# A change to a kernel

A Trainium2 kernel in raw Bass. Each change is traced through the code before it is run; then its result is given, and at the end why.

## The inputs

From the reference program:

~~~python
kernel_name = 'mk_seq_preln_d1_jaxref_r8_1f655e'
_drawn_inputs = setup_inputs
def setup_inputs(seed: int=0):
    np.random.seed(seed)
    _w = jnp.asarray
    def _L0_attn_setup():
        import jax, jax.numpy as jnp
        import numpy as np
        B, T, D, H = (4, 256, 128, 16)
        HD = D // H
        EPS = 1e-05
        NEG = 10000000000.0
        key = jax.random.key(seed)
        k1, k2, k3 = jax.random.split(key, 3)
        return {'target': jax.random.normal(k1, (B, T, D), dtype=jnp.float32), 'w_qkv': jax.random.normal(k2, (D, 3 * D), dtype=jnp.float32) * 0.02, 'w_proj': jax.random.normal(k3, (D, D), dtype=jnp.float32) * (0.02 / np.sqrt(24.0)), 'b_proj': jnp.zeros((D,), dtype=jnp.float32), 'ln_gamma': jnp.ones((D,), dtype=jnp.float32), 'ln_beta': jnp.zeros((D,), dtype=jnp.float32)}
    _L0_attn_in = _L0_attn_setup()
    def _L0_ffn_setup():
        import jax, jax.numpy as jnp
        import numpy as np
        D_MODEL = 128
        D_HIDDEN = 512
        NUM_BANKS = 16
        NUM_SELECTED = 2
        key = jax.random.key(seed)
        ks = jax.random.split(key, 7)
        s = 0.02
        return {'tensor': jax.random.normal(ks[0], (4, 128, D_MODEL), dtype=jnp.float32), 'Wr': jax.random.normal(ks[1], (D_MODEL, NUM_BANKS), dtype=jnp.float32) * s, 'br': jnp.zeros((NUM_BANKS,), dtype=jnp.float32), 'W1': jax.random.normal(ks[2], (NUM_BANKS, D_MODEL, D_HIDDEN), dtype=jnp.float32) * s, 'b1': jnp.zeros((NUM_BANKS, D_HIDDEN), dtype=jnp.float32), 'W2': jax.random.normal(ks[3], (NUM_BANKS, D_HIDDEN, D_MODEL), dtype=jnp.float32) * s, 'b2': jnp.zeros((NUM_BANKS, D_MODEL), dtype=jnp.float32)}
    _L0_ffn_in = _L0_ffn_setup()
    _d = {'L0_attn_target': _L0_attn_in['target'], 'L0_attn_w_qkv': _L0_attn_in['w_qkv'], 'L0_attn_w_proj': _L0_attn_in['w_proj'], 'L0_attn_b_proj': _L0_attn_in['b_proj'], 'L0_attn_ln_gamma': _L0_attn_in['ln_gamma'], 'L0_attn_ln_beta': _L0_attn_in['ln_beta'], 'L0_ffn_Wr': _L0_ffn_in['Wr'], 'L0_ffn_br': _L0_ffn_in['br'], 'L0_ffn_W1': _L0_ffn_in['W1'], 'L0_ffn_b1': _L0_ffn_in['b1'], 'L0_ffn_W2': _L0_ffn_in['W2'], 'L0_ffn_b2': _L0_ffn_in['b2']}
    _x0 = _d['L0_attn_target']
    _d['L0_attn_target'] = jax.random.normal(jax.random.fold_in(jax.random.key(seed), 1), (8, 512, 128), dtype=_x0.dtype)
    del _x0
    return _d
def setup_inputs(seed=0):
    import zlib
    import numpy as np
    out = dict(_drawn_inputs(seed))
    spreads = {'L0_attn_b_proj': (0.0, 0.1),
     'L0_attn_ln_gamma': (1.0, 0.2),
     'L0_attn_ln_beta': (0.0, 0.1),
     'L0_ffn_br': (0.0, 0.8),
     'L0_ffn_b1': (0.0, 0.8),
     'L0_ffn_b2': (0.0, 0.8)}
    factors = {'L0_attn_w_qkv': 8.0,
     'L0_attn_w_proj': 8.0,
     'L0_ffn_Wr': 7.653,
     'L0_ffn_W1': 8.0,
     'L0_ffn_W2': 8.0}
    for name, (base, spread) in spreads.items():
        noise = np.random.default_rng([zlib.crc32(name.encode()), seed]).standard_normal(out[name].shape)
        drawn = base * np.exp(spread * noise) if base else spread * noise
        out[name] = jnp.asarray(drawn.astype(out[name].dtype))
    for name, factor in factors.items():
        out[name] = (out[name] * factor).astype(out[name].dtype)
    return out
~~~

## The kernel

This version passes the check below. Parts that the changes do not touch are left out, as marked.

~~~python
from contextlib import ExitStack
import concourse.bass as bass
from concourse import mybir
F32 = mybir.dt.float32
BF16 = mybir.dt.bfloat16
I32 = mybir.dt.int32
U32 = mybir.dt.uint32
ALU = mybir.AluOpType
ACT = mybir.ActivationFunctionType
AX = mybir.AxisListType
P = 128
EPS = 1e-5
# ... lines 13 to 20 left out
EXTRA = {
# ... lines 22 to 33 left out
    (2, 3): [("SCATTER0", -2)],
    (2, 4): [("LN2N", -1), ("KOUT", 2), ("SCATTER1", -2)],
    (2, 5): [("X1", -1), ("STA", 2)],
# ... lines 37 to 47 stand in the diff
    E, _, HID = w1.shape
    H, HD, G = 16, D // 16, 4
    HH = H // 2
    NT = T // P
    NS = H // G
    ROWS = T * B + P
    TILES = (2 * B * T + E * (P - 1)) // P
    TILES += TILES % 2
    HC = HID // P
    RW = D + 2
    KQ = 9 * HD
    MROW = 96
    SCALE = float(HD) ** -0.5
    assert D == P and NT == 4 and NS == 4 and B % 2 == 0
    routed = nc.dram_tensor("routed_rows", [E * ROWS + P, RW], F32).ap()
# ... lines 63 to 67 left out
    with ctx:
        def sb(name, shape, dt=F32):
            return ctx.enter_context(nc.sbuf_tensor(name, shape, dt))
        def sem(name):
            return ctx.enter_context(nc.semaphore(name))
# ... lines 73 to 75 left out
        before = sb("before", [P, P], BF16)
# ... lines 77 to 84 left out
        w_raw = sb("w_raw", [P, 3 * D])
        wq_p = sb("wq_p", [P, D])
        wk_p = sb("wk_p", [P, D])
        wp = sb("wp", [P, D])
        wr = sb("wr", [P, E])
        brb = sb("brb", [P, E])
# ... lines 91 to 99 stand in the diff
        parts = [sb(f"parts{i}", [P, 3, T], BF16) for i in range(2)]
        resid = sb("resid", [P, T])
        qs = sb("qs", [P, 2, H, T], BF16)
        ks = sb("ks", [P, 2, H, T], BF16)
# ... lines 104 to 113 left out
        xr = sb("xr", [P, NT, D])
        xnr = sb("xnr", [P, NT, D])
# ... lines 116 to 124 left out
        rows = [[sb(f"rows{i}{c}", [P, NT, RW]) for c in range(2)] for i in range(2)]
# ... lines 126 to 146 left out
        nt_f = sb("nt_f", [P, E])
        cum3 = sb("cum3", [P, E, E])
        cum = sb("cum", [P, E])
# ... lines 150 to 162 stand in the diff
        ydest = [sb(f"ydest{i}", [P, 1], U32) for i in range(2)]
        w2s = qs[:, :, :, :].rearrange("p a h t -> p (a h t)").bitcast(F32).rearrange("p (e c m) -> p e c m", e=E, c=HC)
        b2b = pr[:, 0:E * D].rearrange("p (e m) -> p e m", e=E)
        fin = ks[:, :, :, :].rearrange("p a h t -> p (a h t)").bitcast(F32).rearrange("p (n i c d) -> p n i c d", n=B, i=NT, c=2)
        OFF = [0, G * 512, G * 896, G * 1152]
        QN = [T - P * k for k in range(NT)]
        prob_of = [pr[:, OFF[k]:OFF[k] + G * QN[k]].rearrange("p (h q) -> p h q", h=G) for k in range(NT)]
        pU = ctx.enter_context(nc.psum_tensor("pU", [P, 2, 2, 512], F32))
        pS = ctx.enter_context(nc.psum_tensor("pS", [P, 2, 512], F32))
        pO = ctx.enter_context(nc.psum_tensor("pO", [P, 512], F32))
        pM = ctx.enter_context(nc.psum_tensor("pM", [P, 512], F32))
# ... lines 174 to 180 stand in the diff
        s_w1 = sem("w1_in")
        s_w2 = sem("w2_in")
        s_wperm = sem("q_k_weights_ordered")
        s_b1 = sem("b1_turned")
        s_x = [sem(f"x_in{i}") for i in range(2)]
        s_stat = [sem(f"ln{k}_stats") for k in range(3)]
        s_mv = [sem(f"ln{k}_mean_var") for k in range(3)]
        s_coef = [sem(f"ln{k}_coef") for k in range(3)]
        s_norm = [sem(f"ln{k}_normed") for k in range(3)]
# ... lines 190 to 199 left out
        s_qout = sem("q_parts_out")
        s_kout = sem("k_parts_out")
# ... lines 202 to 209 left out
        s_mr = [sem(f"maxima_in_stack{i}") for i in range(2)]
        s_s = sem("bank_scores")
# ... lines 212 to 227 left out
        s_r = sem("router_product")
        s_lg = sem("router_steps")
        s_le = sem("router_exp")
        s_cp = sem("prefix_product")
        s_cs = sem("place_steps")
# ... lines 233 to 245 stand in the diff
        s_y = sem("y_product")
        s_yb = sem("y_bias")
        s_yi = sem("y_rows_known")
        s_yg = sem("y_gated")
        s_ys = [sem(f"y_stored{i}") for i in range(2)]
        s_fin = [sem(f"results_in{i}") for i in range(B)]
# ... lines 252 to 254 left out
        def due(n):
            return max(n, 0) if isinstance(n, int) else n
        def held(eng, n):
            if isinstance(n, int):
                return due(n)
            n = eng.to_reg(n)
            eng.wait_ge(s_const, 1)
            return n
# ... lines 263 to 287 left out
                            do(name, i, g)
                    elif has(0):
                        do(name, i, g)
# ... lines 291 to 309 stand in the diff
                                 q_parts[q, i, half][None, :, :].to_broadcast([3, HD, HH * T])).then_inc(s_st[half], 16)
# ... lines 311 to 322 stand in the diff
                        sp.wait_ge(s_norm[0], held(sp, n + 1))
                        sp.dma_start(xn_store[n].rearrange("(i p) d -> p i d", p=P), xn[:, :, :]).then_inc(s_xout, 16)
                    elif name == "RELOAD":
# ... lines 326 to 328 left out
                        sp.dma_start(xr[:, :, :], x_in[n].rearrange("(i p) d -> p i d", p=P)).then_inc(s_re, 16)
                        sp.dma_start(xnr[:, :, :], xn_store[n].rearrange("(i p) d -> p i d", p=P)).then_inc(s_re, 16)
                    elif name == "QOUT":
# ... lines 332 to 334 left out
                        sp.dma_start(q_parts[pb].rearrange("i g d (h t) -> (g d h) i t", t=T), parts[0][:, :, :]).then_inc(s_qout, 16)
                    elif name == "KOUT":
                        n = b + k
                        sp.wait_ge(s_lo, held(sp, 2 * n + 2))
                        for half in range(2):
                            sp.dma_start(k_parts[pb, half].rearrange("j d (h t) -> (d h) j t", t=T),
                                         parts[1][64 * half:64 * half + 64, :, :]).then_inc(s_kout, 16)
# ... lines 342 to 345 left out
                    elif name == "M":
                        n1 = 4 * b + (4 + g - 1)
                        q, gm = (g - 1) % 2, (g - 1) % 4
                        pq = (pb + 1) % 2 if g else pb
                        sp.wait_ge(s_nmT, held(sp, n1 + 1))
                        if not isinstance(b, int) or n1 >= 2:
                            sp.wait_ge(s_mr[q], held(sp, 8 * (n1 - q)))
                        sp.dma_start(qs[MROW:MROW + 3, pq, G * gm:G * gm + G, :], nmT[q][:, :]).then_inc(s_mr[q], 16)
                    elif name == "STORE1":
                        n = b + k
                        sp.wait_ge(s_x1, held(sp, 2 * n + 2))
                        sp.dma_start(x1[:, 4 * n:4 * n + 4, :] if isinstance(n, int) else x1[:, bass.ds(4 * n, 4), :],
# ... lines 358 to 375 stand in the diff
                sp.wait_ge(s_sc[q], held(sp, 16 * 2 * NT * B // 2))
            sp.wait_ge(s_pad, held(sp, 16 * (E + 1)))
            sp.wait_ge(s_tb, TB_END)
            def load_rows(t, q):
                if not isinstance(t, int) or t >= XG:
                    sp.wait_ge(s_yg, held(sp, t - XG + 1))
                    sp.wait_ge(s_yi, held(sp, t - XG + 1))
                at = sp.value_load(table[0:1, 1, t:t + 1] if isinstance(t, int) else table[0:1, 1, bass.ds(t, 1)],
                                   min_val=0, max_val=E * ROWS)
                sp.dma_start(xg[q][:, :], routed[bass.ds(at, P), :]).then_inc(s_g[q], 16)
            for t in range(XG):
# ... lines 387 to 390 left out
            for q in range(2):
                sp.wait_ge(s_ys[q], held(sp, 16 * TILES // 2))
# ... lines 393 to 398 left out
            sp.wait_ge(s_out, 16 * B)
        @block.gpsimd
        def _(pool):
# ... lines 402 to 408 left out
            pool.iota(iota_i[:, E:2 * E], pattern=[[ROWS, E]], base=0, channel_multiplier=0).then_inc(s_pc, 1)
            pool.iota(iota_i[:, 2 * E:2 * E + NT], pattern=[[2 * P, NT]], base=0, channel_multiplier=2).then_inc(s_pc, 1)
            pool.iota(iota_i[:, 3 * E:3 * E + 1], pattern=[[0, 1]], base=0, channel_multiplier=1).then_inc(s_pc, 1)
            pool.memset(pad_rows[:, 0:D], 0.0).then_inc(s_pc, 1)
            pool.memset(pad_rows[:, D:D + 1], float(SKIP)).then_inc(s_pc, 1)
            pool.memset(pad_rows[:, D + 1:D + 2], 0.0).then_inc(s_pc, 1)
# ... lines 415 to 431 left out
            def step(b, pb, has):
                def do(name, k, g):
# ... lines 434 to 450 left out
                    elif name in ("Q2", "K2"):
                        n, c = b + k, int(name == "K2")
                        pool.wait_ge(s_mid, held(pool, 2 * n + c + 1))
                        pool.tensor_tensor(parts[c][:, 2, :], resid[:, :], parts[c][:, 1, :], ALU.subtract).then_inc(s_lo, 1)
                    elif name in ("LN1C", "LN2C", "LN3C"):
                        n, j = b + k, int(name[2]) - 1
                        pool.wait_ge(s_mv[j], held(pool, n + 1))
                        pool.wait_ge(s_norm[j], held(pool, n))
                        pool.tensor_scalar(veps[:, j, :], mv[:, j, :, 1], EPS, None, ALU.add).then_inc(s_coef[j], 1)
                        pool.wait_ge(s_coef[j], held(pool, 4 * n + 1))
                        pool.tensor_tensor(rstd[:, j, :], veps[:, j, :], neg_half[:, :], ALU.pow).then_inc(s_coef[j], 1)
                        pool.wait_ge(s_coef[j], held(pool, 4 * n + 2))
# ... lines 463 to 468 stand in the diff
                        pool.tensor_tensor(xnr[:, :, :], xnr[:, :, :], bprojb[:, None, :].to_broadcast([P, NT, D]), ALU.add).then_inc(s_xb, 1)
                        pool.tensor_tensor(xr[:, :, :], xr[:, :, :], betab[:, None, :].to_broadcast([P, NT, D]), ALU.add).then_inc(s_xb, 1)
                    elif name == "X1":
                        n = b + k
                        pool.wait_ge(s_norm[1], held(pool, n + 1))
                        pool.tensor_tensor(z[:, :, :], z[:, :, :], gammab[:, None, :].to_broadcast([P, NT, D]), ALU.mult).then_inc(s_x1, 1)
                        pool.wait_ge(s_x1, held(pool, 2 * n + 1))
                        pool.wait_ge(s_xb, held(pool, 2 * n + 2))
                        pool.wait_ge(s_norm[2], held(pool, n))
                        pool.wait_ge(s_x1d, held(pool, 16 * n))
                        pool.tensor_tensor(x1w[:, :, :], z[:, :, :], xr[:, :, :], ALU.add).then_inc(s_x1, 1)
                    elif name.startswith("SCATTER"):
                        n, q = b + k, pb
                        pool.wait_ge(s_cs, held(pool, CS * n + 6))
                        pool.wait_ge(s_row, held(pool, n + 1))
                        i, c = divmod(int(name[-1]), 2)
# ... lines 485 to 490 stand in the diff
                pool.wait_ge(s_yg, held(pool, t + 1))
                pool.wait_ge(s_yi, held(pool, t + 1))
                pool.indirect_dma_start(results[:, :], bass.IndirectOffsetOnAxis(ap=ydest[q][:, 0:1], axis=0), yg[q][:, :], None,
                                        bounds_check=2 * B * T - 1, oob_is_err=False).then_inc(s_ys[q], 16)
            with pool.Fori(0, TILES, 2) as t:
                store(t, 0)
# ... lines 497 to 510 stand in the diff
                        slot, i = 4 * b + g, k
                        kb, h = ([(0, j) for j in range(4)] + [(1, j) for j in range(4)] + [(2, 0), (2, 2), (3, 0)])[i]
                        nh = [1, 1, 2, 4][kb]
                        if h == 0:
                            act.wait_ge(s_pv, due(4 * slot - 3 + kb))
                        act.wait_ge(s_s, 11 * slot + i + 1)
                        act.activation(prob_of[kb][:, h:h + nh, :],
                                       pS[:, (g + i) % 2, 0:nh * QN[kb]].rearrange("p (h q) -> p h q", h=nh),
                                       ACT.Exp, scale=SCALE).then_inc(s_e, 1)
                    elif name == "OE":
                        slot = 4 * b + (g - 1)
                        act.wait_ge(s_pv, 4 * slot + 4)
                        act.wait_ge(s_nt, due(slot))
                        act.copy(oT[:, :], pO[:, :]).then_inc(s_oT, 1)
                    elif name == "M":
                        n1, q = 4 * b + (4 + g - 1), (g - 1) % 2
                        act.wait_ge(s_mt, n1 + 1)
                        act.wait_ge(s_mr[q], due(8 * (n1 - q)))
                        act.copy(nmT[q][:, :], pMb[0:3 * G, 0:T]).then_inc(s_nmT, 1)
                    elif name == "X":
                        act.wait_ge(s_xt, n + 1)
                        act.wait_ge(s_vmm, due(n - 1))
                        act.copy(xnT[pb][:, :], pM[:, :]).then_inc(s_xnT, 1)
# ... lines 534 to 540 stand in the diff
                        act.wait_ge(s_res, 2 * n + c + 1)
                        act.copy(parts[c][:, 1, :], resid[:, :]).then_inc(s_mid, 1)
                    elif name == "V":
                        q = (pb + 1) % 2
                        act.wait_ge(s_vmm, n + 1)
                        act.wait_ge(s_pv, due(16 * (n - 1)))
                        act.copy(va[q][:, :, :, 0:HD], pM[:, :].rearrange("p (i h d) -> p i h d", i=NT, h=H)).then_inc(s_v, 1)
                    elif name == "LN1N":
                        act.wait_ge(s_xt, due(n))
                        act.wait_ge(s_xout, due(16 * n))
                        norm(0, n, xn, xin[pb])
                    elif name == "LN2N":
# ... lines 553 to 559 stand in the diff
                    elif name == "A":
                        act.wait_ge(s_at, n + 1)
                        act.wait_ge(s_pj, due(n))
# ... lines 563 to 584 stand in the diff
                if not isinstance(t, int) or t >= 2:
                    act.wait_ge(s_ys[q % 2], due(8 * (t - q % 2)))
                act.activation(yg[q % 2][:, :], yb[q % 2][:, :], ACT.Identity, scale=xg[q][:, D + 1:D + 2]).then_inc(s_yg, 1)
            act.wait_ge(s_tb, TB_END)
            tile(0, 0)
            for t in range(1, XG):
                tile(t, t)
                gate(t - 1, t - 1)
            with act.Fori(XG, TILES, XG) as t:
                for q in range(XG):
                    tile(t + q, q)
                    gate(t + (q - 1), (q - 1) % XG)
            gate(TILES - 1, XG - 1)
        @block.tensor
        def _(pe):
# ... lines 600 to 605 left out
            pe.wait_ge(*last_left(s_b1, 1))
            pe.transpose(pM[:, 0:E * HC], b1row[:, :], ident[0:E * HC, 0:E * HC]).then_inc(s_b1t, 1)
            pe.wait_ge(s_zero, 1)
# ... lines 609 to 613 left out
            def step(b, pb, has):
                if has(0):
                    last_use[0] = (s_v, b + 1)
                def pv(slot, j, gm, kb, pvp):
                    pe.wait_ge(s_sel, 4 * slot + kb + 1)
                    if kb == 0:
                        pe.wait_ge(s_oT, due(slot))
# ... lines 621 to 624 left out
                def do(name, k, g):
                    n = b + k
                    if name == "S":
                        slot, i = 4 * b + g, k
                        if i == 0:
                            pe.wait_ge(s_mr[g % 2], due(8 * (slot - g % 2) + 16))
                        pe.wait_ge(s_e, due(11 * slot + i - 1))
# ... lines 632 to 637 left out
                        last.then_inc(s_s, 1)
                    elif name == "U":
# ... lines 640 to 643 left out
                        pe.wait_ge(s_red, due(6 * slot + u - 1))
# ... lines 645 to 681 left out
                    elif name == "X":
                        pe.wait_ge(s_norm[0], n + 1)
                        pe.wait_ge(*last_left(s_xnT, n + 1))
                        turn(lambda i: xn[:, i, :], s_xt)
                    elif name in ("Q", "K"):
# ... lines 687 to 689 left out
                        pe.matmul(pM[:, :], (wk_p if c else wq_p)[:, :], xnT[pb][:, :], start=True, stop=True).then_inc(s_qk, 1)
# ... lines 691 to 706 left out
                    elif name == "T":
                        pe.wait_ge(s_norm[2], n + 1)
                        pe.wait_ge(*last_left(s_tT, n + 1))
                        turn(lambda i: rows[pb][0][:, i, 0:D], s_tt)
                    elif name == "R":
# ... lines 712 to 715 left out
                        last.then_inc(s_r, 1)
                    elif name == "C":
                        pe.wait_ge(s_lg, LG * n + 11)
                        pe.wait_ge(*last_left(s_cs, CS * n + 2))
                        for i in range(NT):
                            pe.matmul(pM[:, i * E:(i + 1) * E], before[:, :], hotb[:, i, :], start=(i == 0), stop=False, skip_group_check=True)
                            for j in range(i):
                                pe.matmul(pM[:, i * E:(i + 1) * E], onesb[:, :], hotb[:, j, :], start=False, stop=False, skip_group_check=True)
                        for j in range(NT):
                            last = pe.matmul(pM[:, NT * E:(NT + 1) * E], onesb[:, :], hotb[:, j, :], start=False, stop=(j == NT - 1), skip_group_check=True)
                        last.then_inc(s_cp, 1)
                walk(has, do)
            steps(pe, step)
            pe.wait_ge(s_tb, TB_COLS)
            pe.wait_ge(*last_use[0])
            for j in range(2):
                last = pe.matmul(pM[0:1, j * P:(j + 1) * P], tv[:, 4 + j:5 + j], ident[:, :], start=True, stop=True)
            last.then_inc(s_tm, 1)
# ... lines 734 to 741 stand in the diff
                pe.transpose(pM[:, 0:P], xg[q][:, 0:D], ident[:, :]).then_inc(s_gt, 1)
            def first(t, q):
                pe.wait_ge(s_gT, t + 1)
                pe.wait_ge(s_wc, t + 1)
                if not isinstance(t, int) or t >= 2:
# ... lines 747 to 757 stand in the diff
                    pe.wait_ge(s_yb, due(t - 1))
                for c in range(HC):
                    last = pe.matmul(pS[:, q % 2, 0:D], hid[q % 2][:, c, :], w2s[:, bass.ds(e, 1), c, :].rearrange("p e m -> p (e m)"), start=(c == 0), stop=(c == HC - 1))
                last.then_inc(s_y, 1)
# ... lines 762 to 798 stand in the diff
                    if name == "U":
                        u, slot, q = k, 4 * b + (4 + g), g % 2
                        if u == 0:
                            dve.wait_ge(s_spl, due(4 * slot - 4))
# ... lines 803 to 805 left out
                        if kind == 0:
                            last = dve.tensor_reduce(nmax[q][:, 3, hs], pU[:, u % 2, :, :], AX.X, ALU.max, negate=True)
                        elif kind == 1:
                            dve.tensor_reduce(nmax[q][:, 2, hs], pU[:, u % 2, :, 0:3 * P], AX.X, ALU.max, negate=True)
# ... lines 810 to 813 left out
                    elif name == "N":
# ... lines 815 to 819 left out
                        if gm == 0:
                            dve.wait_ge(s_at, due((b if g else b - 1) - 1))
                        dve.tensor_tensor(on[q][:, :, 32 * gm:32 * gm + 32].rearrange("p i (h d) -> p i h d", h=G), o4[:, :, :, 0:HD],
                                          rsum[:, :, :, None].to_broadcast([P, NT, G, HD]), ALU.mult).then_inc(s_n, 1)
                    elif name in ("Q", "K"):
# ... lines 825 to 827 left out
                        dve.tensor_tensor(resid[:, :], pM[:, :], parts[c][:, 0, :], ALU.subtract).then_inc(s_res, 1)
                    elif name in ("LN1S", "LN2S", "LN3S"):
                        j = int(name[2]) - 1
                        if j == 0:
                            src = xin[pb]
                            dve.wait_ge(s_x[pb], due(8 * (n - pb) + 16))
# ... lines 834 to 839 left out
                        dve.wait_ge(s_mv[j], due(n))
# ... lines 841 to 843 left out
                        dve.wait_ge(s_coef[j], held(dve, 4 * n))
                        dve.wait_ge(s_stat[j], held(dve, n + 1))
# ... lines 846 to 851 stand in the diff
                        dve.wait_ge(s_x1, due(2 * n))
                        dve.tensor_tensor(z[:, :, :], pM[:, :].rearrange("p (i d) -> p i d", i=NT), xnr[:, :, :], ALU.add).then_inc(s_z, 1)
# ... lines 854 to 860 stand in the diff
                        dve.tensor_reduce(lmax[:, :], logit[:, :, :], AX.X, ALU.max, negate=True).then_inc(s_lg, 1)
                        dve.wait_ge(s_lg, a + 2)
                        dve.tensor_tensor(lsub[:, :, :], logit[:, :, :], lmax[:, :, None].to_broadcast([P, NT, E]), ALU.add).then_inc(s_lg, 1)
                    elif name == "TOP":
                        a = LG * n
                        dve.wait_ge(s_le, n + 1)
                        dve.tensor_reduce(psum_[:, :], pe_[:, :, :], AX.X, ALU.add).then_inc(s_lg, 1)
# ... lines 868 to 870 left out
                        dve.tensor_tensor(prob[:, :, :], pe_[:, :, :], prec[:, :, None].to_broadcast([P, NT, E]), ALU.mult).then_inc(s_lg, 1)
# ... lines 872 to 882 left out
                        for c in range(2):
                            last = dve.tensor_tensor(hot[:, c, :, :], iota_e[:, None, :].to_broadcast([P, NT, E]),
# ... lines 885 to 896 stand in the diff
                        dve.tensor_tensor(base[:, :], pM[:, NT * E:(NT + 1) * E], base[:, :], ALU.add).then_inc(s_cs, 1)
                        dve.wait_ge(s_cs, a + 2)
                        for c in range(2):
                            last = dve.tensor_tensor(picked[:, c, :, :], place[:, :, :], hot[:, c, :, :], ALU.mult)
                        last.then_inc(s_cs, 1)
# ... lines 902 to 908 stand in the diff
                            last = dve.tensor_scalar(rows[q][c][:, :, D], res_row[:, :], float(c), None, ALU.add)
# ... lines 910 to 915 stand in the diff
            link = [0]
            def chain(ins):
                link[0] += 1
                ins.then_inc(s_tb, 1)
                dve.wait_ge(s_tb, link[0])
            chain(dve.tensor_copy(pad_at[:, :], base[0:1, :]))
            assert link[0] == TB_PAD
            chain(dve.tensor_tensor(cnt[:, :], base[:, :], region[:, :], ALU.subtract))
            chain(dve.tensor_scalar(cnt_i[:, :], cnt[:, :], float(P - 1), None, ALU.add))
            chain(dve.tensor_scalar(nt_i[:, :], cnt_i[:, :], 7, None, ALU.arith_shift_right))
            chain(dve.tensor_copy(nt_f[:, :], nt_i[:, :]))
            chain(dve.tensor_tensor(cum3[:, :, :], upto[:, :, :], nt_f[:, None, :].to_broadcast([P, E, E]), ALU.mult))
            chain(dve.tensor_reduce(cum[:, :], cum3[:, :, :], AX.X, ALU.add))
            chain(dve.tensor_scalar(done[:, :], cum[:, :], tile_no[:, 0:1], None, ALU.is_le))
            chain(dve.tensor_reduce(tv[:, 0:1], done[:, :], AX.X, ALU.add))
            chain(dve.tensor_tensor(skipped[:, :], done[:, :], nt_f[:, :], ALU.mult))
            chain(dve.tensor_reduce(tv[:, 1:2], skipped[:, :], AX.X, ALU.add))
            chain(dve.tensor_tensor(tv[:, 2:3], tile_no[:, :], tv[:, 1:2], ALU.subtract))
            chain(dve.tensor_scalar(tv[:, 3:4], tv[:, 0:1], float(E), float(P), ALU.is_lt, ALU.mult))
            chain(dve.tensor_tensor(tv[:, 2:3], tv[:, 2:3], tv[:, 3:4], ALU.mult))
            chain(dve.tensor_scalar(tv[:, 4:5], tv[:, 0:1], float(E - 1), None, ALU.min))
# ... lines 937 to 988 stand in the diff
                dve.wait_ge(s_f1, n + 1)
                dve.wait_ge(s_x1d, 16 * B)
                dve.tensor_tensor(x1[:, NT * n:NT * n + NT, :], x1[:, NT * n:NT * n + NT, :], fin[:, n, :, 0, :], ALU.add).then_inc(s_f2, 1)
# ... lines 992 to 1007 left out
~~~

## The check

Each version is built for the chip and then run in the instruction-level simulator with its race detector on. The run must end, and the outputs must be finite and agree with the reference within bounds. A version can fail by a data race, a semaphore race, a deadlock, NaN or inf, wrong values, a read of memory that it has not written, or a refusal by the build. The simulator fills memory that was never written with NaN and refuses most reads of bytes that still belong to an earlier tile. The race detector takes semaphore waits and drains, with what follows from them, as order. Queue order serves between TensorE's matmuls and transposes, except in the row-tile case below; on another engine it does not order a compute instruction's write after an earlier compute instruction's read, whatever the distance. It also counts as data races, when nothing orders them, two engines on one PSUM bank and 32-partition quadrant, reads included; two matmuls from different row tiles of one tiling mode into one bank and quadrant; and two Pool instructions in which different Q7 cores both read or both write the same 16 partitions, the cores being counted from each operand's start partition. A wait on an engine's compute instruction covers its earlier compute instructions. Most reads of SBUF or PSUM bytes last written under another tensor's name are refused, padding included.

## Change 1, to the kernel above

~~~diff
--- before.py
+++ after.py
@@ -37,11 +37,11 @@
     (2, 6): [("SCATTER2", -2)],
     (3, 0): [("LN3S", -1), ("SCATTER3", -2)],
     (3, 1): [("STORE1", -1), ("SCATTER4", -2)],
-    (3, 2): [("LN3C", -1)],
-    (3, 3): [("SCATTER5", -2)],
-    (3, 4): [("LN3N", -1), ("SCATTER6", -2)],
+    (3, 2): [("LN3C", -1), ("SCATTER5", -2)],
+    (3, 3): [("SCATTER6", -2)],
+    (3, 4): [("LN3N", -1), ("SCATTER7", -2)],
     (3, 5): [("V", 1)],
-    (3, 6): [("SCATTER7", -2)],
+    (3, 6): [("LEFT", -2)],
 }
 def moe_block(nc, x_in, w_qkv, w_proj, b_proj, gamma, beta, w_r, b_r, w1, b1, w2, b2, out):
     B, T, D = x_in.shape
@@ -91,9 +91,8 @@
         gammab = sb("gammab", [P, D])
         betab = sb("betab", [P, D])
         bprojb = sb("bprojb", [P, D])
-        b1T = sb("b1T", [P, E * HC])
         b1row = sb("b1row", [E * HC, P])
-        w1s = sb("w1s", [P, E, HID])
+        w1s = sb("w1s", [P, E, HID + HC])
         xin = [sb(f"xin{i}", [P, NT, D]) for i in range(2)]
         xn = sb("xn", [P, NT, D])
         xnT = [sb(f"xnT{i}", [P, T]) for i in range(2)]
@@ -150,13 +149,16 @@
         done = sb("done", [P, E])
         skipped = sb("skipped", [P, E])
         tv = sb("tv", [P, 6])
+        table_f = sb("table_f", [1, 2, P])
         table = sb("table", [1, 2, P], I32)
         pad_at = sb("pad_at", [1, E], I32)
         pad_rows = sb("pad_rows", [P, RW])
         XG = 4
         xg = [sb(f"xg{i}", [P, RW]) for i in range(XG)]
         xgT = [sb(f"xgT{i}", [P, P]) for i in range(2)]
-        w1c = [parts[i][:, :, :].rearrange("p c t -> p (c t)").bitcast(F32)[:, 0:HID] for i in range(2)]
+        w1c = ([parts[i][:, :, :].rearrange("p c t -> p (c t)").bitcast(F32)[:, 0:HID + HC] for i in range(2)]
+               + [rows[i][0][:, :, :].rearrange("p i r -> p (i r)")[:, 0:HID + HC] for i in range(2)])
+        b2c = [buf[:, 0, :] for buf in (xr, xnr, z)] + [resid[:, 0:D]]
         hid = [xnT[i][:, :].rearrange("p (c s) -> p c s", c=HC) for i in range(2)]
         yb = [sb(f"yb{i}", [P, D]) for i in range(2)]
         yg = [sb(f"yg{i}", [P, D]) for i in range(2)]
@@ -174,7 +176,8 @@
         pMb = pM[:, :].bitcast(BF16)
         s_pc = sem("const_steps")
         s_const = sem("const_made")
-        s_dz = sem("stacks_zeroed")
+        s_zk = sem("k_stacks_padded")
+        s_zq = sem("q_stacks_padded")
         s_b1t = sem("b1_product")
         s_zero = sem("zeroed")
         s_w = sem("small_weights_in")
@@ -233,13 +236,14 @@
         s_sc = [sem(f"scattered{i}") for i in range(2)]
         LG, CS, ST = 11, 7, 16 * 4
         s_tb = sem("table_steps")
-        TB_PAD, TB_COLS, TB_END = 1, 16, 17
+        TB_PAD, TB_COLS, TB_END = 1, 16, 20
         s_tm = sem("table_product")
         s_pad = sem("padding_stored")
         s_g = [sem(f"rows_in{i}") for i in range(XG)]
         s_gt = sem("rows_turned")
         s_gT = sem("xgT_ready")
         s_wc = sem("w1_of_tile")
+        s_bc = sem("b2_of_tile")
         s_h = sem("hidden_product")
         s_ha = sem("hidden_act")
         s_hv = sem("hidden_act_vector")
@@ -291,19 +295,22 @@
         block = ctx.enter_context(nc.Block())
         @block.sync
         def _(sp):
-            w_cols = w_qkv
-            small = [(w_raw[:, :], w_cols), (wp[:, :], w_proj), (wr[:, :], w_r),
+            small = [(w_raw[:, :], w_qkv), (wp[:, :], w_proj), (wr[:, :], w_r),
                      (brb[:, :], b_r.partition_broadcast(P)), (gammab[:, :], gamma.partition_broadcast(P)),
                      (betab[:, :], beta.partition_broadcast(P)), (bprojb[:, :], b_proj.partition_broadcast(P)),
                      (b1row[:, :], b1.rearrange("e (c p) -> (e c) p", p=P))]
+            for n in range(2):
+                sp.dma_start(xin[n][:, :, :], x_in[n].rearrange("(i p) d -> p i d", p=P)).then_inc(s_x[n], 16)
             for dst, src in small:
                 sp.dma_start(dst, src).then_inc(s_w, 16)
-            sp.wait_ge(s_zero, 1)
             def stack(n, q, half):
                 sp.wait_ge(s_qout, held(sp, 16 * n + 16))
                 sp.wait_ge(s_kout, held(sp, 32 * n + 32))
                 sp.wait_ge(s_s, held(sp, 44 * (n - 2) + 22 * (half + 1)))
                 sp.wait_ge(s_st[half], held(sp, ST * n))
+                if isinstance(n, int) and n < 2:
+                    sp.wait_ge(s_zk, 2 * n + 2)
+                    sp.wait_ge(s_zq, n + 1)
                 heads = slice(HH * half, HH * half + HH)
                 for i in range(3):
                     sp.dma_start(qs[3 * HD * i:3 * HD * (i + 1), q, heads, :],
@@ -311,12 +318,22 @@
                 sp.dma_start(ks[0:KQ, q, heads, :],
                              k_parts[q, half].rearrange("j d n -> (j d) n")[None, :, :].to_broadcast([3, 3 * HD, HH * T]))\
                     .then_inc(s_st[half], 16)
+            def second_weights():
+                sp.wait_ge(s_s, 11 * NS * B)
+                for q in range(2):
+                    sp.wait_ge(s_mr[q], 16 * NS * B // 2)
+                for e in range(0, E, 4):
+                    sp.dma_start(w2s[:, e:e + 4, :, :].rearrange("p e c m -> p (e c) m"),
+                                 w2[e:e + 4].rearrange("e (c p) m -> p (e c) m", p=P)).then_inc(s_w2, 16)
             def step(b, pb, has):
+                if isinstance(b, int) and b == B:
+                    second_weights()
                 def do(name, k, g):
                     if name == "LOADX":
                         n, q = b + k, (pb + k) % 2
-                        if not isinstance(n, int) or n >= 2:
-                            sp.wait_ge(s_norm[0], held(sp, n - 1))
+                        if isinstance(n, int) and n < 2:
+                            return
+                        sp.wait_ge(s_norm[0], held(sp, n - 1))
                         sp.dma_start(xin[q][:, :, :], x_in[n].rearrange("(i p) d -> p i d", p=P)).then_inc(s_x[q], 16)
                     elif name == "X":
                         n = b + k
@@ -358,18 +375,12 @@
                                      x1w[:, :, :]).then_inc(s_x1d, 16)
                 walk(has, do)
             steps(sp, step)
-            sp.wait_ge(s_s, 11 * NS * B)
-            for q in range(2):
-                sp.wait_ge(s_mr[q], held(sp, 16 * NS * B // 2))
-            for e in range(0, E, 4):
-                sp.dma_start(w2s[:, e:e + 4, :, :].rearrange("p e c m -> p (e c) m"),
-                             w2[e:e + 4].rearrange("e (c p) m -> p (e c) m", p=P)).then_inc(s_w2, 16)
             sp.wait_ge(s_pv, 4 * NS * B)
             sp.dma_start(b2b, b2.rearrange("e m -> (e m)").partition_broadcast(P).rearrange("p (e m) -> p e m", e=E))\
                 .then_inc(s_w2, 16)
             sp.dma_start(routed[E * ROWS:E * ROWS + P, :], pad_rows[:, :]).then_inc(s_pad, 16)
             sp.wait_ge(s_tb, TB_PAD)
-            for e in range(E):
+            for e in range(0, E, 2):
                 at = sp.value_load(pad_at[0:1, e:e + 1], min_val=0, max_val=(e + 1) * ROWS - P)
                 sp.dma_start(routed[bass.ds(at, P), :], pad_rows[:, :]).then_inc(s_pad, 16)
             for q in range(2):
@@ -463,6 +474,10 @@
                         pool.tensor_tensor(nmr0[:, j, :], mv[:, j, :, 0], rstd[:, j, :], ALU.mult).then_inc(s_coef[j], 1)
                         pool.wait_ge(s_coef[j], held(pool, 4 * n + 3))
                         pool.tensor_scalar(nmr[:, j, :], nmr0[:, j, :], -1.0, None, ALU.mult).then_inc(s_coef[j], 1)
+                        if j == 0 and isinstance(n, int) and n < 2:
+                            pool.wait_ge(s_coef[j], 4 * n + 4)
+                            pool.memset(qs[64:P, n, :, :].rearrange("p h t -> p (h t)").bitcast(F32), 0.0).then_inc(s_zq, 1)
+                            pool.wait_ge(s_zq, n + 1)
                     elif name == "XB":
                         n = b + k
                         pool.wait_ge(s_re, held(pool, 32 * n + 32))
@@ -485,6 +500,9 @@
                         pool.indirect_dma_start(
                             routed[:, :], bass.IndirectOffsetOnAxis(ap=dest[q][:, c, i:i + 1], axis=0),
                             rows[q][c][:, i, :], None).then_inc(s_sc[q], 16)
+                    elif name == "LEFT":
+                        n = b + k
+                        pool.wait_ge(s_sc[pb], held(pool, 64 * (n - pb) + 128))
                 walk(has, do)
             steps(pool, step)
             def store(t, q):
@@ -497,14 +515,15 @@
                 store(t + 1, 1)
         @block.scalar
         def _(act):
-            for e in range(0, E, 4):
-                act.dma_start(w1s[:, e:e + 4, :], w1[e:e + 4].rearrange("e p h -> p e h")).then_inc(s_w1, 16)
             def norm(j, n, dst, src):
                 act.wait_ge(s_coef[j], 4 * n + 4)
                 for i in range(NT):
                     last = act.activation(dst[:, i, :], src[:, i, :], ACT.Identity, bias=nmr[:, j, i:i + 1], scale=rstd[:, j, i:i + 1])
                 last.then_inc(s_norm[j], 1)
             def step(b, pb, has):
+                if isinstance(b, int) and b == 0:
+                    for e in range(0, E, 4):
+                        act.dma_start(w1s[:, e:e + 4, 0:HID], w1[e:e + 4].rearrange("e p h -> p e h")).then_inc(s_w1, 16)
                 def do(name, k, g):
                     n = b + k if isinstance(k, int) else None
                     if name == "S":
@@ -534,7 +553,8 @@
                     elif name in ("Q", "K"):
                         c = int(name == "K")
                         act.wait_ge(s_qk, 2 * n + c + 1)
-                        act.wait_ge([s_qout, s_kout][c], due([16, 32][c] * n))
+                        parts_out, each = [(s_qout, 16), (s_kout, 32)][c]
+                        act.wait_ge(parts_out, due(each * n))
                         act.copy(parts[c][:, 0, :], pM[:, :]).then_inc(s_hi, 1)
                     elif name in ("Q2", "K2"):
                         c = int(name == "K2")
@@ -553,7 +573,8 @@
                         norm(1, n, z, z)
                     elif name == "LN3N":
                         q = (pb + 1) % 2
-                        act.wait_ge(s_sc[q], due(64 * (n - q)))
+                        if isinstance(n, int):
+                            act.wait_ge(s_sc[q], due(64 * (n - q)))
                         norm(2, n, rows[q][0][:, :, 0:D], x1w)
                         act.wait_ge(s_norm[2], n + 1)
                         act.copy(rows[q][1][:, :, 0:D], rows[q][0][:, :, 0:D]).then_inc(s_row, 1)
@@ -563,22 +584,24 @@
                         act.copy(aT[:, :], pM[:, :]).then_inc(s_aT, 1)
                     elif name == "T":
                         act.wait_ge(s_tt, n + 1)
-                        act.wait_ge(s_r, due(n))
                         act.copy(tT[:, :], pM[:, :]).then_inc(s_tT, 1)
                     elif name == "TOP":
                         act.wait_ge(s_lg, LG * n + 3)
                         act.activation(pe_[:, :, :], lsub[:, :, :], ACT.Exp).then_inc(s_le, 1)
                 walk(has, do)
             steps(act, step)
+            act.wait_ge(s_tb, TB_PAD)
+            for e in range(1, E, 2):
+                at = act.value_load(pad_at[0:1, e:e + 1], min_val=0, max_val=(e + 1) * ROWS - P)
+                act.dma_start(routed[bass.ds(at, P), :], pad_rows[:, :]).then_inc(s_pad, 16)
             act.wait_ge(s_b1, 1)
             def tile(t, q):
-                e = act.value_load(table[0:1, 0, t:t + 1] if isinstance(t, int) else table[0:1, 0, bass.ds(t, 1)], min_val=0, max_val=E - 1)
                 act.wait_ge(s_h, t + 1)
                 if not isinstance(t, int) or t >= 2:
                     act.wait_ge(s_y, due(t - 1))
-                for c in range(2):
-                    last = act.activation(hid[q % 2][:, c, :], pU[:, q % 2, 0, c * P:(c + 1) * P], ACT.Relu,
-                                          bias=b1T[:, bass.ds(e * HC + c, 1)])
+                for c in range(HC - 1):
+                    last = act.activation(hid[q % 2][:, c, :], pU[:, q % 2, c // 2, (c % 2) * P:(c % 2 + 1) * P], ACT.Relu,
+                                          bias=w1c[q][:, HID + c:HID + c + 1])
                 last.then_inc(s_ha, 1)
             def gate(t, q):
                 act.wait_ge(s_yb, t + 1)
@@ -734,8 +757,10 @@
             pe.wait_ge(s_tb, TB_END)
             pe.wait_ge(s_w1, 16 * 4)
             pe.wait_ge(s_w2, 16 * 5)
-            def expert(t):
-                return pe.value_load(table[0:1, 0, t:t + 1] if isinstance(t, int) else table[0:1, 0, bass.ds(t, 1)], min_val=0, max_val=E - 1)
+            def experts(t):
+                word = pe.value_load(table[0:1, 0, t:t + 1] if isinstance(t, int) else table[0:1, 0, bass.ds(t, 1)],
+                                     min_val=0, max_val=E ** 4 - 1)
+                return [(word // E ** j) % E for j in range(XG)]
             def turn_rows(t, q):
                 pe.wait_ge(s_g[q], due(4 * (t - q) + 16))
                 pe.wait_ge(s_gT, due(t))
@@ -747,11 +772,10 @@
                     pe.wait_ge(s_ha, due(t - 1))
                     pe.wait_ge(s_hv, due(t - 1))
                 for c in range(HC):
-                    last = pe.matmul(pU[:, q % 2, c // 2, (c % 2) * P:(c % 2 + 1) * P], w1c[q % 2][:, c * P:(c + 1) * P],
+                    last = pe.matmul(pU[:, q % 2, c // 2, (c % 2) * P:(c % 2 + 1) * P], w1c[q][:, c * P:(c + 1) * P],
                                      xgT[q % 2][:, :], start=True, stop=True)
                 last.then_inc(s_h, 1)
-            def second(t, q):
-                e = expert(t)
+            def second(t, q, e):
                 pe.wait_ge(s_ha, t + 1)
                 pe.wait_ge(s_hv, t + 1)
                 if not isinstance(t, int) or t >= 2:
@@ -762,37 +786,40 @@
             turn_rows(0, 0)
             first(0, 0)
             turn_rows(1, 1)
+            e = experts(0)
             for t in range(XG):
                 turn_rows(t + 2, (t + 2) % XG)
                 first(t + 1, (t + 1) % XG)
-                second(t, t)
+                second(t, t, e[t])
             with pe.Fori(XG, TILES - XG, XG) as t:
+                e = experts(t)
                 for q in range(XG):
                     turn_rows(t + (q + 2), (q + 2) % XG)
                     first(t + (q + 1), (q + 1) % XG)
-                    second(t + q, q)
+                    second(t + q, q, e[q])
+            e = experts(TILES - XG)
             for t in range(TILES - XG, TILES):
                 if t + 2 < TILES:
                     turn_rows(t + 2, (t + 2) % XG)
                 if t + 1 < TILES:
                     first(t + 1, (t + 1) % XG)
-                second(t, t % XG)
+                second(t, t % XG, e[t % XG])
         @block.vector
         def _(dve):
-            dve.memset(pO[:, :], 0.0)
             for tile_ in va:
                 dve.memset(tile_[:, :, :, HD:HD + 1], 1.0)
-            for stack in (qs, ks):
-                dve.memset(stack[64:P, :, :, :].rearrange("p a h t -> p (a h t)").bitcast(F32), 0.0).then_inc(s_dz, 1)
-            dve.wait_ge(s_dz, 2)
-            dve.memset(ks[MROW:MROW + 3, :, :, :].rearrange("p a h t -> p (a h t)"), 1.0).then_inc(s_zero, 1)
+            dve.memset(pO[:, :], 0.0).then_inc(s_zero, 1)
             dve.wait_ge(s_w, 16 * 8)
             for j, w in enumerate((wq_p, wk_p)):
                 dve.tensor_copy(w[:, :].rearrange("p (g d h) -> p g d h", g=2, d=HD),
                                 w_raw[:, j * D:(j + 1) * D].rearrange("p (g h d) -> p g d h", g=2, h=HH)).then_inc(s_wperm, 1)
             dve.wait_ge(s_b1t, 1)
-            dve.tensor_copy(b1T[:, :], pM[:, 0:E * HC]).then_inc(s_b1, 1)
+            dve.tensor_copy(w1s[:, :, HID:HID + HC], pM[:, 0:E * HC].rearrange("p (e c) -> p e c", e=E)).then_inc(s_b1, 1)
             dve.wait_ge(s_const, 1)
+            def pad_k(q):
+                dve.memset(ks[64:P, q, :, :].rearrange("p h t -> p (h t)").bitcast(F32), 0.0).then_inc(s_zk, 1)
+                dve.wait_ge(s_zk, 2 * q + 1)
+                dve.memset(ks[MROW:MROW + 3, q, :, :].rearrange("p h t -> p (h t)"), 1.0).then_inc(s_zk, 1)
             def step(b, pb, has):
                 def do(name, k, g):
                     n = b + k
@@ -846,6 +873,8 @@
                         for i in range(NT):
                             last = dve.bn_aggr(mv[:, j, i, :], stats[:, j, i, :])
                         last.then_inc(s_mv[j], 1)
+                        if j == 0 and isinstance(n, int) and n < 2:
+                            pad_k(n)
                     elif name == "PROJ":
                         dve.wait_ge(s_pj, n + 1)
                         dve.wait_ge(s_xb, 2 * n + 1)
@@ -854,7 +883,6 @@
                     elif name == "R":
                         a = LG * n
                         dve.wait_ge(s_r, n + 1)
-                        dve.wait_ge(s_cs, due(CS * n))
                         dve.tensor_tensor(logit[:, :, :], pM[:, 0:NT * E].rearrange("p (i e) -> p i e", i=NT),
                                           brb[:, None, :].to_broadcast([P, NT, E]), ALU.add).then_inc(s_lg, 1)
                         dve.wait_ge(s_lg, a + 1)
@@ -885,12 +913,10 @@
                                                      top_f[:, :, c:c + 1].to_broadcast([P, NT, E]), ALU.is_equal)
                         last.then_inc(s_lg, 1)
                         dve.wait_ge(s_lg, a + 10)
-                        dve.wait_ge(s_cp, due(n))
                         dve.tensor_tensor(hotb[:, :, :], hot[:, 0, :, :], hot[:, 1, :, :], ALU.add).then_inc(s_lg, 1)
                     elif name == "C":
                         a, q = CS * n, pb
                         dve.wait_ge(s_cp, n + 1)
-                        dve.wait_ge(s_cs, due(a))
                         dve.tensor_tensor(place[:, :, :], pM[:, 0:NT * E].rearrange("p (i e) -> p i e", i=NT),
                                           base[:, None, :].to_broadcast([P, NT, E]), ALU.add).then_inc(s_cs, 1)
                         dve.wait_ge(s_cs, a + 1)
@@ -902,7 +928,8 @@
                         dve.wait_ge(s_cs, a + 3)
                         dve.tensor_reduce(dest_f[:, :, :], picked[:, :, :, :], AX.X, ALU.add).then_inc(s_cs, 1)
                         dve.wait_ge(s_cs, a + 4)
-                        dve.wait_ge(s_sc[q], due(64 * (n - q)))
+                        if isinstance(n, int):
+                            dve.wait_ge(s_sc[q], due(64 * (n - q)))
                         dve.tensor_copy(dest[q][:, :, :], dest_f[:, :, :]).then_inc(s_cs, 1)
                         for c in range(2):
                             dve.tensor_copy(rows[q][c][:, :, D + 1], top_v[:, :, c])
@@ -910,6 +937,7 @@
                         last.then_inc(s_cs, 1)
                         dve.wait_ge(s_cs, a + 6)
                         dve.tensor_scalar(res_row[:, :], res_row[:, :], float(2 * T), None, ALU.add).then_inc(s_cs, 1)
+                        dve.wait_ge(s_cs, a + 7)
                 walk(has, do)
             steps(dve, step)
             dve.wait_ge(s_cs, CS * B)
@@ -937,52 +965,68 @@
             chain(dve.scalar_tensor_tensor(out=tv[:, 5:6], in0=tv[:, 0:1], scalar=float(ROWS), in1=tv[:, 2:3], op0=ALU.mult, op1=ALU.add))
             assert link[0] == TB_COLS
             dve.wait_ge(s_tm, 1)
-            chain(dve.tensor_copy(table[:, :, :], pM[0:1, 0:2 * P].rearrange("p (j t) -> p j t", j=2)))
+            chain(dve.tensor_copy(table_f[:, :, :], pM[0:1, 0:2 * P].rearrange("p (j t) -> p j t", j=2)))
+            for d in (1, 2):
+                n = P - d
+                chain(dve.scalar_tensor_tensor(out=table_f[:, 0, 0:n], in0=table_f[:, 0, d:P], scalar=float(E ** d),
+                                               in1=table_f[:, 0, 0:n], op0=ALU.mult, op1=ALU.add))
+            chain(dve.tensor_copy(table[:, :, :], table_f[:, :, :]))
             assert link[0] == TB_END
             dve.wait_ge(s_w2, 16 * 5)
             dve.wait_ge(s_w1, 16 * 4)
-            def expert(t):
-                return dve.value_load(table[0:1, 0, t:t + 1] if isinstance(t, int) else table[0:1, 0, bass.ds(t, 1)], min_val=0, max_val=E - 1)
-            def rows_T(t, q):
+            def experts(t):
+                word = dve.value_load(table[0:1, 0, t:t + 1] if isinstance(t, int) else table[0:1, 0, bass.ds(t, 1)],
+                                      min_val=0, max_val=E ** 4 - 1)
+                return [(word // E ** j) % E for j in range(XG)]
+            def rows_T(t, q, e):
                 dve.wait_ge(s_gt, t + 1)
                 if not isinstance(t, int) or t >= 2:
                     dve.wait_ge(s_h, due(t - 1))
                 dve.tensor_copy(xgT[q % 2][:, :], pM[:, 0:P]).then_inc(s_gT, 1)
-                dve.tensor_copy(w1c[q % 2][:, :], w1s[:, bass.ds(expert(t), 1), :].rearrange("p e h -> p (e h)")).then_inc(s_wc, 1)
-            def act_half(t, q, e):
+                if not isinstance(t, int) or t >= XG:
+                    dve.wait_ge(s_ha, due(t - XG + 1))
+                    dve.wait_ge(s_hv, due(t - XG + 1))
+                    dve.wait_ge(s_yb, due(t - XG + 1))
+                dve.tensor_copy(w1c[q][:, :], w1s[:, bass.ds(e, 1), :].rearrange("p e h -> p (e h)")).then_inc(s_wc, 1)
+                dve.tensor_copy(b2c[q], b2b[:, bass.ds(e, 1), :].rearrange("p e m -> p (e m)")).then_inc(s_bc, 1)
+            def act_last(t, q):
                 dve.wait_ge(s_h, t + 1)
                 if not isinstance(t, int) or t >= 2:
                     dve.wait_ge(s_y, due(t - 1))
-                for c in range(2, HC):
-                    last = dve.tensor_scalar(hid[q % 2][:, c, :], pU[:, q % 2, 1, (c - 2) * P:(c - 1) * P],
-                                             b1T[:, bass.ds(e * HC + c, 1)], 0.0, ALU.add, ALU.max)
-                last.then_inc(s_hv, 1)
-            def bias(t, q, e):
+                c = HC - 1
+                dve.tensor_scalar(hid[q % 2][:, c, :], pU[:, q % 2, c // 2, (c % 2) * P:(c % 2 + 1) * P],
+                                  w1c[q][:, HID + c:HID + c + 1], 0.0, ALU.add, ALU.max).then_inc(s_hv, 1)
+            def bias(t, q):
                 if not isinstance(t, int) or t >= 2:
                     dve.wait_ge(s_ys[q % 2], due(8 * (t - q % 2)))
                 dve.tensor_copy(ydest[q % 2][:, :], xg[q][:, D:D + 1]).then_inc(s_yi, 1)
                 dve.wait_ge(s_y, t + 1)
+                dve.wait_ge(s_bc, t + 1)
                 if not isinstance(t, int) or t >= 2:
                     dve.wait_ge(s_yg, due(t - 1))
-                dve.tensor_tensor(yb[q % 2][:, :], pS[:, q % 2, 0:D], b2b[:, bass.ds(e, 1), :].rearrange("p e m -> p (e m)"), ALU.add).then_inc(s_yb, 1)
-            rows_T(0, 0)
-            rows_T(1, 1)
-            act_half(0, 0, expert(0))
+                dve.tensor_tensor(yb[q % 2][:, :], pS[:, q % 2, 0:D], b2c[q], ALU.add).then_inc(s_yb, 1)
+            e = experts(0)
+            rows_T(0, 0, e[0])
+            rows_T(1, 1, e[1])
+            act_last(0, 0)
+            e = experts(2)
             for t in range(XG):
-                rows_T(t + 2, (t + 2) % XG)
-                act_half(t + 1, (t + 1) % XG, expert(t + 1))
-                bias(t, t, expert(t))
+                rows_T(t + 2, (t + 2) % XG, e[t])
+                act_last(t + 1, (t + 1) % XG)
+                bias(t, t)
             with dve.Fori(XG, TILES - XG, XG) as t:
+                e = experts(t + 2)
                 for q in range(XG):
-                    rows_T(t + (q + 2), (q + 2) % XG)
-                    act_half(t + (q + 1), (q + 1) % XG, expert(t + (q + 1)))
-                    bias(t + q, q, expert(t + q))
+                    rows_T(t + (q + 2), (q + 2) % XG, e[q])
+                    act_last(t + (q + 1), (q + 1) % XG)
+                    bias(t + q, q)
+            e = experts(TILES - XG + 2)
             for t in range(TILES - XG, TILES):
                 if t + 2 < TILES:
-                    rows_T(t + 2, (t + 2) % XG)
+                    rows_T(t + 2, (t + 2) % XG, e[t % XG])
                 if t + 1 < TILES:
-                    act_half(t + 1, (t + 1) % XG, expert(t + 1))
-                bias(t, t % XG, expert(t))
+                    act_last(t + 1, (t + 1) % XG)
+                bias(t, t % XG)
             for n in range(B):
                 dve.wait_ge(s_fin[n], 16)
                 dve.tensor_tensor(fin[:, n, :, 0, :], fin[:, n, :, 0, :], fin[:, n, :, 1, :], ALU.add).then_inc(s_f1, 1)
~~~

### Trace

1. The hunks, in order.
- EXTRA: SCATTER5 to 7 move earlier; new Pool step `LEFT` at (3, 6), k = -2.
- SBUF: `b1T` goes; `w1s` grows to [P, 16, 516]; new `table_f`; `w1c` gets four slots (`parts[0..1]`, `rows[0..1][0]`); `b2c` aliases `xr`, `xnr`, `z`, `resid`.
- Semaphores: `s_dz` goes; `s_zk`, `s_zq`, `s_bc` are new; `TB_END` = 20.
- SP: first two `xin` loads hoisted; `s_zero` wait replaced by `s_zk`/`s_zq` waits in `stack`; `w2s` load moves to step b == B; even-e padding only.
- Pool: memset of `qs[64:P, n]` after LN1C; `LEFT` waits on `s_sc[pb]`.
- ACT: `w1s` load moves into step 0; the `s_sc` wait in LN3N only for int n; `s_r` wait in T dropped; odd-e padding; `tile` does chunks 0 to 2, bias from `w1c`.
- PE: `experts` unpacks four ids from one word; `w1c[q]`.
- DVE: new prologue, `pad_k`, waits dropped in R, TOP, C, wait added at the end of C, table packing, `rows_T`, `act_last`, `bias`.

2. Padding of the stacks. `pad_k(0)` takes `s_zk` to 1, waits for 1, takes it to 2; `pad_k(1)` ends at 4. `stack` waits `s_zk` ≥ 2n+2, so 2 and 4, and `s_zq` ≥ n+1. The `ks` load of rows 0:72 overlaps the memset of 64:128 and follows it through these waits. The M load into `qs[96:99, pq]` has no `s_zq` wait of its own. It waits `s_nmT`, which follows `s_mt`, and the maxima come from the U matmuls over the stacked `qs`; the U waits (lines 640 to 643) are left out. For n1 = 4b+3+g, the parity is pb at g = 0 and pb+1 otherwise, always the batch whose maxima were just formed.

3. Does the Pool memset break the Q7 rule? It writes `qs`, which no printed Pool instruction touches. It is preceded by `pool.wait_ge(s_coef[j], 4 * n + 4)` and followed by `pool.wait_ge(s_zq, n + 1)`, so it overlaps neither neighbour. Bitcast of [64, 8192] bf16 gives 4096 fp32, aligned.

4. `s_zero` now fires on the `pO` memset, which is issued last and covers the `va` memsets. PE waits `s_zero` ≥ 1 before its steps.

5. `LEFT`. Batch n with parity q adds 8 × 16 = 128 to `s_sc[q]`. After batch n the count is 128((n-q)/2+1) = 64(n-q)+128: n = 0 gives 128, n = 3 gives 256, n = 7 gives 512, equal to SP's final `16*2*NT*B//2`. All eight scatters are issued by (3, 4), before (3, 6), so the wait can be met. No later scatter of that parity is issued before it.

6. Does `LEFT` reach ACT's LN3N for register n? In step b, `LEFT` covers batch b-2. Batch b is the next user of that parity, and LN3N(-1) writes it in step b+1 at (3, 4). ACT first waits `s_coef[2]` ≥ 4n+4, raised by Pool LN3C(-1) at (3, 2) of step b+1, which stands after `LEFT` of step b on Pool. The rewrite of `rows[q]` is ordered.

7. DVE's C for batch n writes `dest[q]` and columns D, D+1. Its chain runs `s_cp` ← `s_lg` ← `s_r` ← T ← `s_norm[2]` ≥ n+1, which is the LN3N of step 6. The scatters of batch n-2 have therefore ended.

8. Dropped waits. R's `s_cs` ≥ 7n and C's `s_cs` ≥ a are replaced by `dve.wait_ge(s_cs, a + 7)` at the end of C(n-1), provided R(n) follows C(n-1) in DVE order, which the old wait required to avoid a hang. The `s_cp` ≥ n wait before `hotb` is covered by C(n-1)'s own `s_cp` wait. ACT's `s_r` ≥ n before writing `tT`: PE issues R(n-1) before T(n) if the old wait was satisfiable through the shared `pM`, and ACT waits `s_tt` ≥ n+1. The Trainium skill, "TensorE: Matmul & The Clock Gate", states that matmuls finish in program order, and a wait covers earlier instructions.

9. `second_weights` overwrites `qs`. It waits `s_s` ≥ 352 and `s_mr` ≥ 256. The last S slots run in step 7 and need only SP work of step 7 or earlier. The highest n1 = 31 is issued at b = 7, g = 0, so 16 loads per parity precede step 8. U matmuls precede S on PE.

10. Padding DMAs. SP issues 1 + 8, ACT 8; SP waits for 16 × 17 = 272, the full sum. ACT waits `s_tb` ≥ 1 for `pad_at`.

11. Table packing. Links: 16, copy 17, two packs 18 and 19, copy 20 = `TB_END`. The pack writes `[0:127]` while reading `[1:128]` of the same row within one instruction; the source runs ahead of the destination. The Trainium skill, "VectorE: DVE Perf Modes", limits the corrupting two-port mode to single-source ops, and this op has two inputs. Results: a[i] = e[i]+16e[i+1], then a[i]+256a[i+2], at most 65535, exact in fp32. TILES = (8192+2032)//128 = 79, made 80, so indices 78 to 81 lie inside 128. Whether the builder accepts the overlap, or `//` and `%` on a loaded value, is not visible in the printed lines.

12. Expert indices. DVE: `experts(0)` serves tiles 0, 1; `experts(2)` tiles 2 to 5; t = 4 gives 6 to 9; t = 72 gives 74 to 77; `experts(78)` serves 78, 79 with e[0], e[1]. PE: `experts(t)` with e[q] for t+q, tail `experts(76)`. All match.

13. Slot reuse. `rows_T(t)` rewrites `w1c[t%4]` and `b2c[t%4]` after `s_ha`, `s_hv`, `s_yb` ≥ t-3, the ends of tile t-4; `s_h` ≥ t-1 covers PE's read. `bias(t-4)` is issued two trips earlier, so no cycle forms. ACT's bias read follows `s_h` ← `s_wc`. `bias` waits `s_bc` ≥ t+1. Rows hold 520 floats, parts 768; 516 fits. Aliases are views of the same tensors.

14. First writes into aliased buffers. `rows` last scatters: SP waits `s_sc` before `load_rows`, then `s_g` → `s_gt`. `xr`, `xnr`, `z`: last read by X1(7) and PROJ(7), upstream of LN3(7) and C(7). `parts` DMAs out precede stacks and scores. `w1s[..., 512:516]` is ordered by ACT-independent `chain` waits on DVE, which cover the prologue copy.

15. PSUM banks. ACT's chunk 2 reads `pU[:, q % 2, 1, 0:128]`. `act_last` with c = 3 reads `pU[:, q % 2, 1, 128:256]`. `pU` is [P, 2, 2, 512] fp32, so index [q%2, 1] is one 2 KiB bank, all 128 partitions. Before the change ACT kept to [.., 0] and DVE to [.., 1]. For tile 0 both wait only `s_h` ≥ 1; ACT has no `s_hv` wait, and DVE's `s_ha` wait sits in `rows_T` for t ≥ 4 and concerns tile t-4. The Trainium skill, "PSUM — Partial Sum Buffer", states that ScalarE and VectorE reads of one bank and quadrant collide even at disjoint columns, and the check counts this as a race.

16. Weighing. Steps 2 to 14 close on printed waits, with small open risks in the builder's handling of step 11 and the left-out U waits. Step 15 is unordered on every schedule from tile 0 onward. The run should reach the expert phase and be stopped there by a PSUM bank conflict between ACT's chunk 2 and `act_last`.

Verdict before the run: it fails with a data race (chance of passing: 3 in 100).

### Result

The version failed with a data race.

~~~text
PsumBankConflict: PSUM bank conflict (core 0): DVE READ(pU) and the earlier Activation READ(pU) both use PSUM bank 1, partitions 0-31, and nothing orders them: the earlier instruction is Activation instruction #607 and engine DVE is only synchronized with Activation instructions through #596.
Prior Instruction I-3799 : ACT Activation out=[dt.float32@xnT0_set+256:[[512, 128], [1, 128]]] in=[dt.float32@pU_set+512:[[2048, 128], [1, 128]], dt.float32@parts0_set+514:[[768, 128], [1, 1]], 1, 0] func=ActivationFunctionType.Relu  update:S[hidden_act]++1
Current Instruction I-9087 : DVE TensorScalarPtr wait:S[hidden_product]>=1 out=[dt.float32@xnT0_set+384:[[512, 128], [1, 128]]] in=[dt.float32@pU_set+640:[[2048, 128], [1, 128]], dt.float32@parts0_set+515:[[768, 128], [1, 1]], 0] op0=AluOpType.add reverse0=False op1=AluOpType.max reverse1=False apply_transpose=False is_tensor_scalar_addr=False is_scalar_tensor_tensor=False is_tensor_tensor_scan=False negate_second_output=False  update:S[hidden_act_vector]++1
~~~

## Trying a fix

Step 15 found it: Activation #607 (I-3799) reads chunk 2 at `pU_set+512`, DVE I-9087 reads chunk 3 at `+640`, both in bank 1; DVE's sync stops at #596. The repair gives each engine its own bank, which keeps the three-to-one split without a new wait.

~~~diff
--- before.py
+++ after.py
@@ -601,5 +601,5 @@
                     act.wait_ge(s_y, due(t - 1))
                 for c in range(HC - 1):
-                    last = act.activation(hid[q % 2][:, c, :], pU[:, q % 2, c // 2, (c % 2) * P:(c % 2 + 1) * P], ACT.Relu,
+                    last = act.activation(hid[q % 2][:, c, :], pU[:, q % 2, 0, c * P:(c + 1) * P], ACT.Relu,
                                           bias=w1c[q][:, HID + c:HID + c + 1])
                 last.then_inc(s_ha, 1)
@@ -773,5 +773,5 @@
                     pe.wait_ge(s_hv, due(t - 1))
                 for c in range(HC):
-                    last = pe.matmul(pU[:, q % 2, c // 2, (c % 2) * P:(c % 2 + 1) * P], w1c[q][:, c * P:(c + 1) * P],
+                    last = pe.matmul(pU[:, q % 2, c // (HC - 1), (c % (HC - 1)) * P:(c % (HC - 1) + 1) * P], w1c[q][:, c * P:(c + 1) * P],
                                      xgT[q % 2][:, :], start=True, stop=True)
                 last.then_inc(s_h, 1)
@@ -995,5 +995,5 @@
                     dve.wait_ge(s_y, due(t - 1))
                 c = HC - 1
-                dve.tensor_scalar(hid[q % 2][:, c, :], pU[:, q % 2, c // 2, (c % 2) * P:(c % 2 + 1) * P],
+                dve.tensor_scalar(hid[q % 2][:, c, :], pU[:, q % 2, 1, 0:P],
                                   w1c[q][:, HID + c:HID + c + 1], 0.0, ALU.add, ALU.max).then_inc(s_hv, 1)
             def bias(t, q):
~~~

Chunks 0 to 2 fill columns 0:384 of bank `[q % 2, 0]`, read by ACT alone; chunk 3 fills 0:128 of `[q % 2, 1]`, read by DVE alone. PE still waits for `s_ha` and `s_hv` before it reuses either bank. No semaphore count or space total moves. The risk lies in what the early stop hid: slot reuse of `w1c` and `b2c`, and the packed expert ids inside the register loops, which trace on paper. Chance of passing: 83 in 100.

The patched version passed the check.

The pass confirms that ACT and DVE no longer meet unordered in a `pU` bank, and that nothing the early stop hid fails the check; a chip run was not made. The patch cures the fault: PE's matmuls and both reads follow one new layout. It adds no wait and gives up neither ACT's three chunks nor the overlap of the two reads.

## Why change 1 failed

The deciding rule, on which the message and the Trainium skill, "PSUM — Partial Sum Buffer", agree: two engines must not use one bank and quadrant unordered, reads and disjoint columns included. Before the change `tile` and DVE's part waited for the same counts before these reads; ACT's fixed index 0 and DVE's index 1 kept the reads apart. A chip would be harmed whenever the two reads overlap in time, with a collision error and mostly wrong data by that page (not run).

The trace in hindsight. Step 15 decided it, with the right cause. Steps 2 (the U waits), 8 (the order of R, C and T), 9 ("U matmuls precede S on PE") and 14 rested partly on left-out lines. The patched version differs from the failing one only in the `pU` layout, so its pass settles those doubts for the check, and also step 11's doubt whether the builder accepts the overlapping `table_f` pack and `//` and `%` on a loaded value. What the overlapping pack does on a chip is not run. The trace named no second fault, and the run showed none.

To carry over. When a change shifts the split of PSUM evacuation between ScalarE and VectorE, work out the bank of every slice that each engine now reads. Accesses by two engines to disjoint columns of one bank and quadrant must still be ordered, or be moved to separate banks or quadrants.
